# A change to a kernel

A Trainium2 kernel in raw Bass for eight cores. Each change is traced through the code before it is run; then its result is given, and at the end why.

## The inputs

The reference program's inputs, by name, type and shape, before any split over the cores:

~~~text
L0_attn_a_x: float32 [8, 2048, 1024]
L0_attn_a_Wq: float32 [1024, 1024]
L0_attn_a_Wk: float32 [1024, 1024]
L0_attn_a_Wv: float32 [1024, 1024]
L0_attn_b_norm1_w: float32 [1024]
L0_attn_b_Wq: float32 [1024, 1024]
L0_attn_b_Wk: float32 [1024, 1024]
L0_attn_b_Wv: float32 [1024, 1024]
L0_attn_b_beta_w: float32 [1024, 1]
L0_attn_b_beta_b: float32 [1]
L0_attn_b_Wo: float32 [1024, 1024]
L0_attn_b_alpha_logit: float32 [1024]
L0_attn_b_norm2_w: float32 [1024]
L0_attn_b_w_gate: float32 [1024, 2048]
L0_attn_b_w_up: float32 [1024, 2048]
L0_attn_b_w_down: float32 [2048, 1024]
L0_ffn_w_router: float32 [1024]
L0_ffn_W1: float32 [1024, 4096]
L0_ffn_b1: float32 [4096]
L0_ffn_W2: float32 [4096, 1024]
L0_ffn_b2: float32 [1024]
~~~

## The kernel

This version passes the check below. Parts that the changes do not touch are left out, as marked.

~~~python
import numpy as np
import ml_dtypes
from contextlib import ExitStack
import concourse.bass as bass
import concourse.mybir as mybir
from concourse.bass_utils import run_bass_kernel_spmd
F32 = mybir.dt.float32
BF16 = mybir.dt.bfloat16
I32 = mybir.dt.int32
AF = mybir.ActivationFunctionType
ALU = mybir.AluOpType
AX = mybir.AxisListType.X
BF = ml_dtypes.bfloat16
P = 128
B = 8
T = 2048
D = 1024
# ... lines 18 to 21 left out
NT = T // P
ND = D // P
# ... lines 24 to 29 left out
def build_consts():
# ... lines 31 to 35 left out
    ii = np.arange(P)[None, :]
# ... lines 37 to 42 left out
    c['nlater'] = (T - 1 - tok).astype(np.float32)
    c['nident16'] = (-np.eye(P, dtype=np.float32)).astype(BF)
    c['eps_ln'] = np.full((P, 1), 1e-05, dtype=np.float32)
    c['eps_rms'] = np.full((P, 1), 1e-06, dtype=np.float32)
# ... lines 47 to 49 left out
SIGNALS = [
    [('a_wv0', 16), ('ab_xrl0', 64), ('ab_m_dmm', 32)],
    [('a_wv1', 16), ('ab_xrl1', 64), ('ab_m_xadd', 64)],
    [('a_wq', 16), ('ab_vecs', 80), ('ab_wg0', 16)],
    [('a_wk', 16), ('ab_wv_ld', 16), ('ab_wu0', 16)],
# ... lines 55 to 70 stand in the diff
    [('a_qev', 16), ('ab_wos', 1)],
    [('a_stat', 32), ('ab_pmm', 64)],
    [('a_coef', 32), ('ab_pev', 64)],
# ... lines 74 to 151 left out
class Mem:
# ... lines 153 to 155 left out
    def sb(self, name, shape, dtype):
        return self.es.enter_context(self.nc.sbuf_tensor(name, list(shape), dtype))
    def ps(self, name, shape, dtype=F32):
        return self.es.enter_context(self.nc.psum_tensor(name, list(shape), dtype))
def build_nc():
# ... lines 161 to 163 left out
    wD = {}
    for nm, shape in [('aWq', [D, D]), ('aWk', [D, D]), ('aWv', [D, D]), ('f_router', [1, D]), ('fW1', [D, FF]), ('fb1', [P, FF // P]), ('fW2', [FF, D]), ('fb2', [1, D]), ('b_n1', [P, D // P]), ('bWq', [D, D]), ('bWk', [D, D]), ('bWv', [D, D]), ('b_betaw', [P, D // P]), ('b_betab', [1, 1]), ('bWo', [D, D]), ('b_alpha', [P, D // P]), ('b_n2', [P, D // P]), ('b_gate', [D, HID]), ('b_up', [D, HID]), ('b_down', [HID, D])]:
        wD[nm] = nc.dram_tensor(nm, shape, F32, kind='ExternalInput').ap()
    cD = {}
    for nm, arr in consts.items():
        dt = BF16 if arr.dtype == BF else F32
        cD[nm] = nc.dram_tensor('c_' + nm, list(arr.shape), dt, kind='ExternalInput').ap()
# ... lines 171 to 178 left out
def emit(b, consts, cD, wD, x_all, out, sel_dram, y_dram):
# ... lines 180 to 188 left out
    def sem(name):
        return handles[name]
    def at(name, count):
        return bases[name] + count
    def total(name):
        return totals[name]
    bc_reg = nc.gpsimd.alloc_register('bc_reg')
    bc2_reg = nc.gpsimd.alloc_register('bc2_reg')
    x_tok = b.sb('x_tok', (P, NT * D), F32)
    cS = {}
    for nm, arr in consts.items():
        dt = BF16 if arr.dtype == BF else F32
        cS[nm] = b.sb('cs_' + nm, arr.shape, dt)
    st = {nm: b.sb('st_' + nm, (P, NT), F32) for nm in ['rstd', 'nmr', 'rstd1']}
    ag2 = b.sb('st_ag2', (P, 2 * NT), F32)
# ... lines 204 to 221 left out
    bn12 = mv[:, 0:12 * NT]
    ab_v8, ab_rec8, ab_sq8 = (dotw[:, k * 2 * NT:(k + 1) * 2 * NT] for k in range(3))
    m_rec, m_score, m_dot, m_a1, m_a2, m_red = (coef[:, k * NT:(k + 1) * NT] for k in range(6))
# ... lines 225 to 244 stand in the diff
    def stage_psum(name):
        es_ps = ExitStack()
        pa = [es_ps.enter_context(nc.psum_tensor(f'{name}_a{i}', [P, 512], F32)) for i in range(6)]
# ... lines 248 to 262 stand in the diff
    def emit_attn_a():
        wv32 = at_kib('wv32', (P, ND * D), F32, 0)
        y_fm = at_kib('y_fm', (P, ND * T), BF16, 0)
        wq16 = at_kib('wq16', (P, ND * D), BF16, 32)
        wk16 = at_kib('wk16', (P, ND * D), BF16, 32)
        ring = at_kib('ring', (P, 2 * NSLOT * D), F32, 48)
        wvd = at_kib('wvd', (P, D), F32, 32)
        s_fm = at_kib('s_fm', (P, 2 * T), F32, 66)
        decay = at_kib('decay', (P, T), F32, 100)
        wvs_bc = at_kib('wvs_bc', (P, D), F32, 112)
        ownln = at_kib('ownln', (P, D), BF16, 116)
        ownfm = at_kib('ownfm', (P, D), BF16, 118)
        y16 = at_kib('y16', (P, D), BF16, 120)
# ... lines 276 to 298 left out
        def attn_a_sync(s):
            for h in range(2):
                s.dma_start(out=wv32[:, 4 * h * D:4 * (h + 1) * D].rearrange('p (k n) -> p k n', k=4),
                            in_=wD['aWv'].rearrange('(k p) n -> p k n', p=P)[:, 4 * h:4 * h + 4, :]).then_inc(sem(f'a_wv{h}'), 16)
            for u in range(NUNIT):
                if u >= NSLOT:
                    old = u - NSLOT
                    s.wait_ge(sem('a_ymm'), at('a_ymm', old + 1))
                    if old % 4 == 0:
                        s.wait_ge(sem('a_ownln'), at('a_ownln', old // 4 + 1))
# ... lines 309 to 313 left out
        def attn_a_gpsimd(g):
            g.reg_mov(bc_reg, T // 2 - 1)
            g.reg_mov(bc2_reg, T - 1)
            for nm in consts:
                g.dma_start(out=cS[nm][:, :], in_=cD[nm]).then_inc(sem('ld_c'), 16)
            g.wait_ge(sem('a_wvmm'), at('a_wvmm', 1))
            g.dma_start(out=wq16[:, :].rearrange('p (k n) -> p k n', k=ND),
                        in_=wD['aWq'].rearrange('(k p) n -> p k n', p=P)).then_inc(sem('a_wq'), 16)
            for gi in range(NGRP):
                g.wait_ge(sem('a_coef'), at('a_coef', gi + 1))
                for j in range(4):
# ... lines 325 to 327 left out
                    g.tensor_scalar(out=diag_of(n), in0=cS['ident32'][:, :], scalar1=coef[:, n:n + 1], scalar2=1.0,
                                    op0=ALU.mult, op1=ALU.mult).then_inc(sem('a_diag'), 1)
            g.wait_ge(sem('a_qmm'), at('a_qmm', NT))
# ... lines 331 to 338 stand in the diff
                tt = c + side * (NT // 2)
                g.wait_ge(sem('a_prod'), at('a_prod', i + 1))
                if i >= 4:
                    g.wait_ge(sem(f'a_xadd{i % 4}'), at(f'a_xadd{i % 4}', 16 * (i // 4)))
                g.dma_start(out=x_tok[:, tt * D:(tt + 1) * D], in_=x_all[0, tt * P:(tt + 1) * P, :],
                            accum_op=ALU.add).then_inc(sem(f'a_xadd{i % 4}'), 16)
                if i == 7:
                    g.dma_start(out=mod_buf[0]['w1'][:, :].rearrange('p (k n) -> p k n', k=ND),
                                in_=wD['fW1'].rearrange('(k p) n -> p k n', p=P)[:, :, 0:D]).then_inc(sem('v0_ldw1'), 16)
                if i == 11:
                    g.dma_start(out=mod_buf[0]['w2'][:, :].rearrange('p (k n) -> p k n', k=ND),
                                in_=wD['fW2'].rearrange('(k p) n -> p k n', p=P)[:, 0:ND, :]).then_inc(sem('v0_ldw2'), 16)
        @blk.scalar
        def attn_a_scalar(s):
            def stats(gi):
# ... lines 354 to 362 left out
                for q, j in enumerate(js):
                    n = 4 * gi + j
                    ii = s.activation(out=scr_s[:, q * D:(q + 1) * D], in_=x_tile(n), func=AF.Square, scale=-1.0 / 32.0,
                                      bias=mv[:, 2 * n:2 * n + 1], accum_out=mv[:, 2 * n + 1:2 * n + 2])
                ii.then_inc(sem('a_stat'), 1)
            def own_norm(tt):
# ... lines 369 to 375 left out
                s.activation(out=ownln[:, :], in_=x_tile(B * tt), func=AF.Identity, scale=orst[:, tt:tt + 1],
                             bias=onmr[:, tt:tt + 1]).then_inc(sem('a_ownln'), 1)
# ... lines 378 to 389 left out
            ii.then_inc(sem('a_wvsum_s'), 1)
# ... lines 391 to 397 left out
            for i in range(NT):
# ... lines 399 to 406 left out
                s.activation(out=scr_s[:, D:2 * D], in_=x_tok[:, tt * D:(tt + 1) * D], func=AF.Square, scale=-1.0 / 32.0,
                             bias=ag2[:, 2 * tt:2 * tt + 1], accum_out=ag2[:, 2 * tt + 1:2 * tt + 2]).then_inc(sem('a_tstat'), 1)
        @blk.tensor
        def attn_a_tensor(t):
# ... lines 411 to 415 left out
            ii.then_inc(sem('a_wvmm'), 1)
# ... lines 417 to 428 left out
            def own_project(tt):
                t.wait_ge(sem('a_ownln'), at('a_ownln', tt + 1))
                if tt >= 1:
                    t.wait_ge(sem('a_ownev'), at('a_ownev', tt))
                for dt in range(ND):
                    ii = t.transpose(out=trq[:, dt * P:(dt + 1) * P], in_=ownln[:, dt * P:(dt + 1) * P],
                                     identity=cS['ident16'][:, :])
# ... lines 436 to 448 left out
            def y_transpose(tt):
# ... lines 450 to 452 left out
                for dt in range(ND):
                    ii = t.transpose(out=try_[:, dt * P:(dt + 1) * P], in_=y16[:, dt * P:(dt + 1) * P],
                                     identity=cS['ident16'][:, :])
# ... lines 456 to 478 left out
        def attn_a_vector(v):
# ... lines 480 to 534 left out
            v.wait_ge(sem('a_wvsum_s'), at('a_wvsum_s', 1))
            v.wait_ge(sem('ld_c'), at('ld_c', total('ld_c')))
# ... lines 537 to 541 left out
            v.wait_ge(sem('a_wvmm'), at('a_wvmm', 1))
# ... lines 543 to 562 left out
            v.memset(decay[:, :], GAMMA)
            v.drain()
            def router_dot(i):
# ... lines 566 to 574 stand in the diff
                v.tensor_tensor_scan(out=sc[:, 1:T], data0=decay[:, 1:T], data1=mps[c % 2][:, 1:T], initial=0.0,
                                     op0=ALU.mult, op1=ALU.add).then_inc(sem('a_scan'), 1)
# ... lines 577 to 579 left out
                for side in range(2):
                    tt = c + side * (NT // 2)
                    v.tensor_tensor(out=x_tok[:, tt * D:(tt + 1) * D], in0=x_tok[:, tt * D:(tt + 1) * D],
                                    in1=sc[:, side::2], op=ALU.mult).then_inc(sem('a_prod'), 1)
# ... lines 584 to 588 left out
    def bn_tile_hook(v, tt):
        v.drain()
        v.bn_stats(bn12[:, 12 * tt:12 * tt + 6], x_tok[:, tt * D:tt * D + 512])
        v.bn_stats(bn12[:, 12 * tt + 6:12 * tt + 12], x_tok[:, tt * D + 512:(tt + 1) * D])
    def emit_mod(inv):
        V = f'v{inv}_'
        NQ4 = FF // D
# ... lines 596 to 601 stand in the diff
        selv = sel_dram.ap()
        xn32 = xn.bitcast(F32)
        xni = xn.bitcast(I32)
        meta_w = xn32[:, :].rearrange('p (tt e) -> p tt e', tt=NT)[:, :, 513]
        meta_i = xni[:, :].rearrange('p (tt e) -> p tt e', tt=NT)[:, :, 512]
        sel_i = sel_tok.bitcast(I32)[:, :].rearrange('p (c e) -> p c e', c=8)[:, :, 512]
        sel_w = sel_tok.bitcast(F32)[:, :].rearrange('p (c e) -> p c e', c=8)[:, :, 513]
        es_ps = ExitStack()
        bc = es_ps.enter_context(nc.psum_tensor(V + 'bc', [P, T], F32))
        rk = es_ps.enter_context(nc.psum_tensor(V + 'rk', [P, 512], F32))
        selps = [es_ps.enter_context(nc.psum_tensor(V + f'selps{i}', [P, D], BF16)) for i in range(2)]
        es_ps.close()
        es_ps = ExitStack()
# ... lines 615 to 618 left out
        def mod_gpsimd(g):
            for tt in range(NT):
                g.wait_ge(sem(V + 'idx'), at(V + 'idx', tt // 4 + 1))
                g.wait_ge(sem(V + 'xn'), at(V + 'xn', tt + 1))
# ... lines 623 to 625 left out
            for q in range(1, NQ4):
                g.wait_ge(sem(V + 'h1mm'), at(V + 'h1mm', 16 * q))
                g.dma_start(out=w1[:, :].rearrange('p (k n) -> p k n', k=ND),
                            in_=wD['fW1'].rearrange('(k p) n -> p k n', p=P)[:, :, q * D:(q + 1) * D]).then_inc(sem(V + 'ldw1'), 16)
                g.wait_ge(sem(V + 'h2mm'), at(V + 'h2mm', 16 * q))
                g.dma_start(out=w2[:, :].rearrange('p (k n) -> p k n', k=ND),
                            in_=wD['fW2'].rearrange('(k p) n -> p k n', p=P)[:, q * ND:(q + 1) * ND, :]).then_inc(sem(V + 'ldw2'), 16)
            if inv == 0:
                g.wait_ge(sem(V + 'h1mm'), at(V + 'h1mm', 64))
                g.dma_start(out=bwk[:, :].rearrange('p (k n) -> p k n', k=ND), in_=wD['bWk'].rearrange('(k p) n -> p k n', p=P)).then_inc(sem('ab_wk_ld'), 16)
# ... lines 636 to 664 left out
            v.reciprocal(out=m_rec[:, :], in_=m_rec[:, :]).then_inc(sem(V + 'inv'), 1)
# ... lines 666 to 687 left out
                ii.then_inc(sem(V + 'cmp'), 1)
# ... lines 689 to 724 left out
        def mod_scalar(s):
            s.wait_ge(sem(V + 'inv'), at(V + 'inv', 1))
# ... lines 727 to 730 left out
            for tt in range(NT):
                s.activation(out=xn[:, tt * SELW:tt * SELW + D], in_=x_tok[:, tt * D:(tt + 1) * D], func=AF.Identity,
                             scale=st['rstd'][:, tt:tt + 1], bias=st['nmr'][:, tt:tt + 1]).then_inc(sem(V + 'xn'), 1)
            for tt in range(NT):
                s.activation(out=x_tok[:, tt * D:(tt + 1) * D], in_=x_tok[:, tt * D:(tt + 1) * D], func=AF.Identity,
                             scale=st['rstd1'][:, tt:tt + 1], bias=st['nmr'][:, tt:tt + 1]).then_inc(sem(V + 'xln'), 1)
            s.wait_ge(sem('ld_fb1'), at('ld_fb1', 16))
            s.wait_ge(sem(V + 'meta'), at(V + 'meta', 1))
            for n in range(64):
# ... lines 740 to 742 left out
                s.activation(out=h1q[:, ft * D + h * 512:ft * D + (h + 1) * 512], in_=h1ps[n % 4][:, :], func=AF.Gelu_apprx_tanh,
                             bias=fb1_s[:, q * 8 + ft:q * 8 + ft + 1]).then_inc(sem(V + 'gelu'), 1)
            for rt in range(8):
                s.wait_ge(sem(V + 'h2ev'), at(V + 'h2ev', 48 + 2 * rt + 2))
                s.activation(out=acc[:, rt * D:(rt + 1) * D], in_=acc[:, rt * D:(rt + 1) * D], func=AF.Identity,
                             scale=w_sel[:, rt:rt + 1]).then_inc(sem(V + 'fin'), 1)
        @blk.tensor
        def mod_tensor(t):
# ... lines 751 to 760 left out
                t.wait_ge(sem(V + 'cmp'), at(V + 'cmp', J + 1))
# ... lines 762 to 767 left out
            for c in range(8):
# ... lines 769 to 771 left out
                for dt in range(ND):
                    ii = t.transpose(out=selps[c % 2][:, dt * P:(dt + 1) * P], in_=sel_tok[:, c * SELW + dt * P:c * SELW + (dt + 1) * P],
                                     identity=cS['ident16'][:, :])
# ... lines 775 to 806 left out
    ab_rstd = bstat[:, 32:48]
    ab_ms = bstat[:, 48:64]
# ... lines 809 to 815 left out
    ab_s1 = yag[:, 48:64]
    ab_e1 = yag[:, 64:80]
    n1w = yag[:, 0:8]
# ... lines 819 to 829 stand in the diff
        v_fm = at_kib('v_fm', (P, ND * T), BF16, 0)
        q_fm = at_kib('q_fm', (P, ND * T), BF16, 0)
        u_tok = at_kib('u_tok', (P, NT * D), BF16, 34)
        h_fm = at_kib('h_fm', (P, ND * T), BF16, 66)
        gq3 = at_kib('gq3', (P, 16384), BF16, 66)
        k_fm = at_kib('k_fm', (P, ND * T), BF16, 98)
        inv_mt = at_kib('inv_mt', (P, NT * P), BF16, 130)
        rot_b = at_kib('rot_b', (P, 2 * D), BF16, 130)
        xt16 = x_tok.bitcast(BF16)
# ... lines 839 to 864 left out
        def fm_sb(buf, sb, dt, lo=0, hi=512):
# ... lines 866 to 893 left out
            return lst[il * n // 4:(il + 1) * n // 4]
        def tile_no(kind, I, j):
# ... lines 896 to 901 stand in the diff
            g.dma_start(out=n1w, in_=wD['b_n1']).then_inc(sem(V + 'vecs'), 16)
            g.dma_start(out=n2w, in_=wD['b_n2']).then_inc(sem(V + 'vecs'), 16)
            g.dma_start(out=alph, in_=wD['b_alpha']).then_inc(sem(V + 'vecs'), 16)
            g.dma_start(out=btw, in_=wD['b_betaw']).then_inc(sem(V + 'vecs'), 16)
            g.dma_start(out=swv_tmp[0:1, 0:1], in_=wD['b_betab']).then_inc(sem(V + 'vecs'), 16)
            g.wait_ge(sem(V + 'hem'), at(V + 'hem', 4))
            g.dma_start(out=bwo.rearrange('p (k n) -> p k n', k=ND), in_=wD['bWo'].rearrange('(k p) n -> p k n', p=P)).then_inc(sem(V + 'wo_ld'), 16)
            g.wait_ge(sem(V + 'hem'), at(V + 'hem', 8))
            g.dma_start(out=bwq.rearrange('p (k n) -> p k n', k=ND), in_=wD['bWq'].rearrange('(k p) n -> p k n', p=P)).then_inc(sem(V + 'wq_ld'), 16)
        @blk.sync
        def attn_b_sync(s):
            s.wait_ge(sem('v0_sadd'), at('v0_sadd', 128))
            xv_ = x_tok[:, :].rearrange('p (tt d) -> p tt d', tt=NT)
# ... lines 915 to 917 left out
            for i in range(NT):
                if i % 4 == 0:
                    if i < 8:
                        s.wait_ge(sem(V + 'pmm'), at(V + 'pmm', 32 * (i // 4 + 1)))
                    else:
                        s.wait_ge(sem(V + 'omm'), at(V + 'omm', i))
                if i >= 4:
                    s.wait_ge(sem(V + 'xl'), at(V + 'xl', i - 3))
                s.dma_start(out=x_tok[:, i * D:(i + 1) * D], in_=y_dram[i * P:(i + 1) * P, :]).then_inc(sem(V + f'xrl{i % 4}'), 16)
        @blk.vector
        def attn_b_vector(v):
# ... lines 929 to 1001 left out
            for g, kind, lev in INV:
# ... lines 1003 to 1008 left out
                                    in1=cS['ident16'][:, :].unsqueeze(1).to_broadcast([P, 4, P]), op=ALU.add).then_inc(sem(V + 'invTe'), 1)
# ... lines 1010 to 1015 left out
                else:
                    v.wait_ge(sem(V + 'invC'), at(V + 'invC', k))
                    v.drain()
                    v.tensor_tensor(out=inv_mt[:, cols], in0=bankC[:, :], in1=inv_mt[:, cols], op=ALU.add).then_inc(sem(V + 'invCe'), 1)
# ... lines 1020 to 1027 left out
            def qk_evict(I, j):
# ... lines 1029 to 1032 left out
                if j >= 4 * I:
                    ii = v.tensor_tensor(out=dst[:, jj * P:(jj + 1) * P], in0=bankQ[:, jj * P:(jj + 1) * P],
                                         in1=cS['mask_jle'][:, :], op=ALU.mult)
# ... lines 1036 to 1039 left out
                ii.then_inc(sem(V + 'tev1'), 1)
            def o_add(i):
                v.wait_ge(sem(V + 'xl'), at(V + 'xl', i + 1))
                v.wait_ge(sem(V + 'omm'), at(V + 'omm', i + 1))
                for h in range(2):
                    lo = i * D + h * 512
# ... lines 1046 to 1051 stand in the diff
            for i in range(NT):
# ... lines 1053 to 1058 stand in the diff
                v.wait_ge(sem(V + 'umm0'), at(V + 'umm0', i + 1))
                v.tensor_copy(u_tok[:, i * D:i * D + 512], w_ps(i, 0)[:, :]).then_inc(sem(V + 'uev0'), 1)
                if i >= 1:
                    o_add(i - 1)
# ... lines 1063 to 1068 stand in the diff
            def norm_sqrt(g):
                s.wait_ge(sem(V + 'rec'), at(V + 'rec', g + 1))
                s.activation(out=ab_sq8[:, 8 * g:8 * g + 8], in_=ab_rec8[:, 8 * g:8 * g + 8], func=AF.Sqrt).then_inc(sem(V + 'sq'), 1)
            def h_tile(tt):
# ... lines 1073 to 1076 left out
                s.activation(out=rot_b[:, tt % 2 * D:(tt % 2 + 1) * D], in_=x_tok[:, tt * D:(tt + 1) * D], func=AF.Identity,
                             scale=asc[:, tt:tt + 1], bias=bsc[:, tt:tt + 1]).then_inc(sem(V + 'hem'), 1)
            def k_evict(n):
                sb, c = divmod(n, ND)
                s.wait_ge(sem(V + 'kmm'), at(V + 'kmm', n + 1))
                s.activation(out=fm_sb(k_fm, sb, c), in_=pj[n % 4][:, :], func=AF.Identity).then_inc(sem(V + 'kev'), 1)
# ... lines 1083 to 1085 left out
            for g in range(4):
                for u in range(8):
# ... lines 1088 to 1090 left out
                    if g == 3 and u == 1:
# ... lines 1092 to 1094 left out
                        s.activation(out=ab_beta[:, :], in_=bank[2][:, 0:NT], func=AF.Sigmoid, bias=ab_bb[:, 0:1]).then_inc(sem(V + 'beta'), 1)
# ... lines 1096 to 1100 left out
            for n in range(64):
                s.wait_ge(sem(V + 'pmm'), at(V + 'pmm', n + 1))
                if n < 32:
                    tt, h = divmod(n, 2)
                    ii = s.activation(out=u_tok[:, tt * D + h * 512:tt * D + (h + 1) * 512], in_=pj[n % 4][:, :], func=AF.Identity,
                                      scale=ab_kn[:, tt:tt + 1])
                else:
                    sb, c = divmod(n - 32, ND)
                    ii = s.activation(out=fm_sb(q_fm, sb, c), in_=pj[n % 4][:, :], func=AF.Identity)
                ii.then_inc(sem(V + 'pev'), 1)
            def g_evict(I, j):
                lo = (max(-1, j - 4 * I) + 1) * P
                n = tile_no('g', I, j)
                s.wait_ge(sem(V + 'tmm0'), at(V + 'tmm0', n + 1))
                s.activation(out=g_tile(I, j)[:, lo:512], in_=bankG[:, lo:512], func=AF.Identity).then_inc(sem(V + 'tev0'), 1)
            for kind, I, j in tiles_of(0):
                if kind == 'g':
                    g_evict(I, j)
            for i in range(NT):
# ... lines 1120 to 1125 stand in the diff
                s.wait_ge(sem(V + 'umm1'), at(V + 'umm1', i + 1))
                s.activation(out=u_tok[:, i * D + 512:(i + 1) * D], in_=w_ps(i, 1)[:, :], func=AF.Identity).then_inc(sem(V + 'uev1'), 1)
                s.wait_ge(sem(V + f'xrl{i % 4}'), at(V + f'xrl{i % 4}', 16 * (i // 4 + 1)))
                s.activation(out=x_tok[:, i * D:(i + 1) * D], in_=x_tok[:, i * D:(i + 1) * D], func=AF.Identity, scale=ab_s1[:, i:i + 1],
                             bias=ab_nb[:, i:i + 1]).then_inc(sem(V + 'xl'), 1)
# ... lines 1131 to 1136 stand in the diff
                t.wait_ge(sem(V + 'hem'), at(V + 'hem', tt + 1))
                if tt >= 2:
                    t.wait_ge(sem(V + 'hev'), at(V + 'hev', tt - 1))
                for dt in range(ND):
                    ii = t.transpose(out=htr[tt % 2][:, dt * P:(dt + 1) * P], in_=rot_b[:, tt % 2 * D + dt * P:tt % 2 * D + (dt + 1) * P],
                                     identity=cS['ident16'][:, :])
# ... lines 1143 to 1241 left out
            def kq_tile(kind, I, j):
# ... lines 1243 to 1245 left out
                lo = (jj + 1) * P if kind == 'g' else max(0, jj) * P
# ... lines 1247 to 1277 left out
            def o_row(i):
# ... lines 1279 to 1281 left out
                t.wait_ge(sem(V + 'tev1'), at(V + 'tev1', tile_no('q', I, 4 * I + 3) + 1))
# ... lines 1283 to 1287 left out
                ii.then_inc(sem(V + 'omm'), 1)
# ... lines 1289 to 1292 left out
            for i in range(NT):
                if i >= 1:
                    w_last(i)
# ... lines 1296 to 1304 stand in the diff
                        t.wait_ge(sem(V + 'tev0'), at(V + 'tev0', tile_no('g', I1, 4 * I1 + 2) + 1))
                        w_first(i + 1)
                        for x in lst[2:]:
                            kq_tile(*x)
                    else:
                        for x in lst[2:]:
                            kq_tile(*x)
                        t.wait_ge(sem(V + 'tev0'), at(V + 'tev0', tile_no('g', I1, 4 * I1 + 2) + 1))
# ... lines 1313 to 1316 left out
    def emit_mlp():
        V = 'ab_'
        NTB = NT // 4
# ... lines 1320 to 1354 stand in the diff
                        fi = gidx * ND + ft
                        v.wait_ge(sem(V + 'm_umm'), at(V + 'm_umm', fi + 1))
                        v.wait_ge(sem(V + 'm_sil'), at(V + 'm_sil', fi + 1))
                        v.drain()
                        ii = v.tensor_tensor(out=prod_t[:, ft * 512:(ft + 1) * 512], in0=psA[2 + ft % 2][:, 0:512], in1=gate_t[:, ft * 512:(ft + 1) * 512], op=ALU.mult)
                        ii.then_inc(sem(V + 'm_pev'), 1)
                    for ttl in range(4):
                        v.wait_ge(sem(V + 'm_dmm'), at(V + 'm_dmm', 4 * gidx + ttl + 1))
                        v.drain()
                        tt = tb * 4 + ttl
                        for nh in range(2):
                            src = psA[4 + ttl % 2][:, 0:512] if nh == 0 else psR[:, ttl % 2 * 512:ttl % 2 * 512 + 512]
# ... lines 1367 to 1411 stand in the diff
                            t.wait_ge(sem(V + 'm_sil'), at(V + 'm_sil', fi - 1))
# ... lines 1413 to 1418 stand in the diff
                            t.wait_ge(sem(V + 'm_pev'), at(V + 'm_pev', fi - 1))
# ... lines 1420 to 1425 stand in the diff
                        if di >= 2:
                            t.wait_ge(sem(V + 'm_xadd'), at(V + 'm_xadd', 2 * (di - 1)))
                        for nh in range(2):
                            dst = psA[4 + ttl % 2][:, 0:512] if nh == 0 else psR[:, ttl % 2 * 512:ttl % 2 * 512 + 512]
# ... lines 1430 to 1433 left out
        def mlp_gpsimd(g):
            def load_gate(fh):
                g.dma_start(out=wg_buf[:, :].rearrange('p (k n) -> p k n', k=ND), in_=wD['b_gate'].rearrange('(k p) n -> p k n', p=P)[:, :, fh * D:(fh + 1) * D]).then_inc(sem(V + f'wg{fh}'), 16)
            def load_up(fh):
                g.dma_start(out=wu_buf[:, :].rearrange('p (k n) -> p k n', k=ND), in_=wD['b_up'].rearrange('(k p) n -> p k n', p=P)[:, :, fh * D:(fh + 1) * D]).then_inc(sem(V + f'wu{fh}'), 16)
            def load_down(fh):
                g.dma_start(out=wd_buf[:, :].rearrange('p (k n) -> p k n', k=ND), in_=wD['b_down'].rearrange('(k p) n -> p k n', p=P)[:, fh * ND:(fh + 1) * ND, :]).then_inc(sem(V + f'wd{fh}'), 16)
            g.wait_ge(sem(V + 'omm'), at(V + 'omm', 12))
            g.wait_ge(sem(V + 'tmm0'), at(V + 'tmm0', total(V + 'tmm0')))
            g.wait_ge(sem(V + 'tmm1'), at(V + 'tmm1', total(V + 'tmm1')))
            load_up(0)
            load_down(0)
# ... lines 1446 to 1455 stand in the diff
            load_up(1)
# ... lines 1457 to 1471 stand in the diff
_CACHE = {}
def kernel(L0_attn_a_x, L0_attn_a_Wq, L0_attn_a_Wk, L0_attn_a_Wv, L0_attn_b_norm1_w, L0_attn_b_Wq, L0_attn_b_Wk, L0_attn_b_Wv, L0_attn_b_beta_w, L0_attn_b_beta_b, L0_attn_b_Wo, L0_attn_b_alpha_logit, L0_attn_b_norm2_w, L0_attn_b_w_gate, L0_attn_b_w_up, L0_attn_b_w_down, L0_ffn_w_router, L0_ffn_W1, L0_ffn_b1, L0_ffn_W2, L0_ffn_b2):
# ... lines 1474 to 1482 left out
    for c in range(B):
        m = dict(common)
# ... lines 1485 to 1488 left out
~~~

## The check

Each version is built for the chip and then run in the instruction-level simulator with its race detector on. The run must end, and the outputs must be finite and agree with the reference within bounds. A version can fail by a data race, a semaphore race, a deadlock, NaN or inf, wrong values, a read of memory that it has not written, or a refusal by the build. The simulator fills memory that was never written with NaN and refuses most reads of bytes that still belong to an earlier tile.

## Change 1, to the kernel above

~~~diff
--- before.py
+++ after.py
@@ -55,16 +55,16 @@
     [('a_wvsum_v', 1), ('ab_xrl2', 64), ('ab_m_sil', 64)],
     [('a_wvsum_s', 1), ('ab_xrl3', 64), ('ab_m_hem', 16)],
     [('a_wvdiag', 1), ('ab_asig', 1), ('ab_m_htr', 16)],
-    [('a_wvmm', 1), ('ab_hem', 16), ('ab_m_hev', 32)],
-    [('a_ld0', 128), ('ab_htr', 16), ('ab_m_rstd', 1)],
-    [('a_ld1', 128), ('ab_hev', 16), ('ab_m_ms', 1)],
+    [('a_wvmm', 1), ('ab_hem', 16), ('ab_m_hev', 16)],
+    [('a_ld0', 128), ('ab_htr', 16), ('ab_m_rstd', 5)],
+    [('a_ld1', 128), ('ab_hev', 16), ('ab_m_ms', 5)],
     [('a_ld2', 128), ('ab_bmm', 1), ('ab_m_gmm', 64)],
     [('a_ld3', 128), ('ab_bbv', 1), ('ab_m_umm', 64)],
     [('a_ld4', 128), ('ab_beta', 1), ('ab_m_pev', 64)],
-    [('a_ld5', 128), ('ab_vmm', 8), ('ab_wgs0', 1)],
-    [('a_ld6', 128), ('ab_vscan', 8), ('ab_wgs1', 1)],
-    [('a_ld7', 128), ('ab_kmm', 32), ('ab_wus0', 1)],
-    [('a_ownln', 16), ('ab_kev', 32), ('ab_wus1', 1)],
+    [('a_ld5', 128), ('ab_vmm', 8)],
+    [('a_ld6', 128), ('ab_vscan', 8)],
+    [('a_ld7', 128), ('ab_kmm', 32)],
+    [('a_ownln', 16), ('ab_kev', 32)],
     [('a_owntr', 16), ('ab_dgmm', 4)],
     [('a_ownev', 16), ('ab_ssv', 1)],
     [('a_qmm', 16), ('ab_P0', 1)],
@@ -225,20 +225,20 @@
     arena = (nc.sbuf_base + 31) // 32 * 32
     def at_kib(name, shape, dtype, kib):
         return nc.alloc_sbuf_tensor_at(name, list(shape), dtype, offset=arena + int(kib * 1024))
-    xfm16 = at_kib('xln_fm', (P, ND * T), BF16, 32)
+    xfm16 = at_kib('xln_fm', (P, ND * T), BF16, 98)
     wg_buf = at_kib('wg_buf', (P, ND * D), BF16, 66)
     xb16 = at_kib('gate_prod', (P, 8192), BF16, 82)
-    wu_buf = at_kib('wu_buf', (P, ND * D), BF16, 98)
+    wu_buf = at_kib('wu_buf', (P, ND * D), BF16, 16)
     wd_buf = at_kib('wd_buf', (P, ND * D), BF16, 0)
-    rot_ = at_kib('rot', (P, 2 * D), BF16, 116)
-    xln_rot = [rot_[:, 0:D], rot_[:, D:2 * D]]
     dot_scr = at_kib('dot_scr', (P, 2 * D), BF16, 116)
-    r_bc = at_kib('r_bc', (P, D), F32, 120)
-    b2_bc = at_kib('b2_bc', (P, D), F32, 124)
+    m_rot = [at_kib('m_rot0', (P, D), BF16, 32), at_kib('m_rot1', (P, D), BF16, 134.25)]
+    dot_scrs = [[dot_scr[:, 0:D], dot_scr[:, D:2 * D]], [m_rot[0][:, :], m_rot[1][:, :]]]
+    r_bcs = [at_kib('r_bc', (P, D), F32, 120), at_kib('r_bc1', (P, D), F32, 130.25)]
+    b2_bcs = [at_kib('b2_bc', (P, D), F32, 124), at_kib('b2_bc1', (P, D), F32, 84)]
     bwk = at_kib('bwk', (P, ND * D), BF16, 34)
     bwv = at_kib('bwv', (P, ND * D), BF16, 50)
     MOD_AT = [dict(xn=0, acc=0, sel_fm=34, w1=50, sel_tok=66, h1q=66, w2=84, sdg=100, cmp=108),
-              dict(xn=32, acc=32, sel_fm=81, w1=16, sel_tok=64.25, h1q=64.25, w2=98, sdg=0, cmp=8)]
+              dict(xn=98, acc=98, sel_fm=0, w1=34, sel_tok=66, h1q=66, w2=50, sdg=16, cmp=24)]
     MOD_SHAPE = dict(xn=((P, NT * SELW), BF16), acc=((P, 8 * D), F32), sel_fm=((P, ND * D), BF16), w1=((P, ND * D), BF16),
                      sel_tok=((P, 8 * SELW), BF16), h1q=((P, 8 * D), BF16), w2=((P, ND * D), BF16), sdg=((P, T), F32), cmp=((P, 2 * T), BF16))
     mod_buf = [{nm: at_kib(f'm{inv}_{nm}', MOD_SHAPE[nm][0], MOD_SHAPE[nm][1], kib) for nm, kib in MOD_AT[inv].items()} for inv in range(2)]
@@ -248,15 +248,15 @@
         pr = es_ps.enter_context(nc.psum_tensor(f'{name}_r', [P, 1024], F32))
         es_ps.close()
         return pa, pr
-    def center_router(v):
+    def center_router(v, r_bc):
         v.tensor_reduce(out=m_red[:, 0:1], in_=r_bc[:, :], axis=AX, op=ALU.add)
         v.drain()
         v.tensor_scalar(out=m_red[:, 0:1], in0=m_red[:, 0:1], scalar1=-1.0 / D, scalar2=None, op0=ALU.mult)
         v.drain()
         v.tensor_scalar(out=r_bc[:, :], in0=r_bc[:, :], scalar1=m_red[:, 0:1], scalar2=None, op0=ALU.add)
         v.drain()
-    def router_dot_tile(v, tt, i):
-        v.scalar_tensor_tensor(out=dot_scr[:, i % 2 * D:(i % 2 + 1) * D], in0=x_tok[:, tt * D:(tt + 1) * D], scalar=1.0, in1=r_bc[:, :],
+    def router_dot_tile(v, inv, tt, i):
+        v.scalar_tensor_tensor(out=dot_scrs[inv][i % 2], in0=x_tok[:, tt * D:(tt + 1) * D], scalar=1.0, in1=r_bcs[inv][:, :],
                                op0=ALU.mult, op1=ALU.mult, accum_out=m_dot[:, tt:tt + 1])
         if i % 2 == 1:
             v.drain()
@@ -331,8 +331,8 @@
             g.dma_start(out=wk16[:, :].rearrange('p (k n) -> p k n', k=ND),
                         in_=wD['aWk'].rearrange('(k p) n -> p k n', p=P)).then_inc(sem('a_wk'), 16)
             g.wait_ge(sem('a_ytr'), at('a_ytr', NT))
-            g.dma_start(out=r_bc[:, :], in_=wD['f_router'][0, :].partition_broadcast(P)).then_inc(sem('v0_ldr'), 16)
-            g.dma_start(out=b2_bc[:, :], in_=wD['fb2'][0, :].partition_broadcast(P)).then_inc(sem('v0_ldb2'), 16)
+            g.dma_start(out=r_bcs[0][:, :], in_=wD['f_router'][0, :].partition_broadcast(P)).then_inc(sem('v0_ldr'), 16)
+            g.dma_start(out=b2_bcs[0][:, :], in_=wD['fb2'][0, :].partition_broadcast(P)).then_inc(sem('v0_ldb2'), 16)
             g.dma_start(out=fb1_s[:, :], in_=wD['fb1']).then_inc(sem('ld_fb1'), 16)
             for i in range(NT):
                 c, side = divmod(i, 2)
@@ -566,9 +566,9 @@
                 c, side = divmod(i, 2)
                 tt = c + side * (NT // 2)
                 v.wait_ge(sem(f'a_xadd{i % 4}'), at(f'a_xadd{i % 4}', 16 * (i // 4 + 1)))
-                router_dot_tile(v, tt, i)
+                router_dot_tile(v, 0, tt, i)
             v.wait_ge(sem('v0_ldr'), at('v0_ldr', 16))
-            center_router(v)
+            center_router(v, r_bcs[0])
             for c in range(ND):
                 sc = s_fm[:, (c % 2) * T:(c % 2 + 1) * T]
                 v.wait_ge(sem('a_mmm'), at('a_mmm', c + 1))
@@ -596,6 +596,7 @@
         L = mod_buf[inv]
         xn, acc, sel_fm, sel_tok, h1q, w1, w2 = (L[k] for k in ('xn', 'acc', 'sel_fm', 'sel_tok', 'h1q', 'w1', 'w2'))
         sdg, cmp_ = L['sdg'], L['cmp']
+        b2_bc = b2_bcs[inv]
         mean_f = -32.0 if inv == 0 else -1.0
         dst = y_dram if inv == 0 else out
         dst_ap = y_dram.ap() if inv == 0 else out
@@ -819,11 +820,43 @@
     n2w = yag[:, 8:16]
     alph = yag[:, 16:24]
     btw = yag[:, 24:32]
-    def scale_rows_by(v, buf, gcol, nblk, width, done):
-        for dt in range(nblk):
-            ii = v.tensor_scalar(out=buf[:, dt * width:(dt + 1) * width], in0=buf[:, dt * width:(dt + 1) * width], scalar1=gcol[:, dt:dt + 1], scalar2=None, op0=ALU.mult)
+    es_mtr = ExitStack()
+    es_mtr.enter_context(nc.psum_tensor('ab_mpad', [P, T], F32))
+    mtr = [es_mtr.enter_context(nc.psum_tensor(f'ab_mtr{i}', [P, D], BF16)) for i in range(2)]
+    es_mtr.close()
+    def m_group_sums(v, lo, hi):
         v.drain()
-        v.tensor_copy(buf[0:1, 0:1], buf[0:1, 0:1]).then_inc(sem(done), 1)
+        for tt in range(lo, hi):
+            v.bn_aggr(ag2[:, 2 * tt:2 * tt + 2], bn12[:, 12 * tt:12 * tt + 12])
+        v.drain()
+        v.tensor_tensor(out=ab_ms[:, lo:hi], in0=ag2[:, 2 * lo:2 * hi:2], in1=ag2[:, 2 * lo:2 * hi:2], op=ALU.mult)
+        v.drain()
+        v.scalar_tensor_tensor(out=ab_ms[:, lo:hi], in0=ag2[:, 2 * lo + 1:2 * hi:2], scalar=1e-06, in1=ab_ms[:, lo:hi],
+                               op0=ALU.add, op1=ALU.add)
+        v.drain()
+        v.reciprocal(out=ab_ms[:, lo:hi], in_=ab_ms[:, lo:hi]).then_inc(sem('ab_m_ms'), 1)
+    def m_group_root(s, lo, hi):
+        s.wait_ge(sem('ab_m_ms'), at('ab_m_ms', (8, 12, 14, 15, 16).index(hi) + 1))
+        s.activation(out=ab_rstd[:, lo:hi], in_=ab_ms[:, lo:hi], func=AF.Sqrt).then_inc(sem('ab_m_rstd'), 1)
+        s.drain()
+    def m_normalize(s, tt):
+        if tt >= 2:
+            s.wait_ge(sem('ab_m_htr'), at('ab_m_htr', tt - 1))
+        s.activation(out=m_rot[tt % 2][:, :], in_=x_tok[:, tt * D:(tt + 1) * D], func=AF.Identity,
+                     scale=ab_rstd[:, tt:tt + 1]).then_inc(sem('ab_m_hem'), 1)
+    def m_transpose(t, tt):
+        t.wait_ge(sem('ab_m_hem'), at('ab_m_hem', tt + 1))
+        if tt >= 2:
+            t.wait_ge(sem('ab_m_hev'), at('ab_m_hev', tt - 1))
+        for dt in range(ND):
+            ii = t.transpose(out=mtr[tt % 2][:, dt * P:(dt + 1) * P], in_=m_rot[tt % 2][:, dt * P:(dt + 1) * P],
+                             identity=cS['ident16'][:, :])
+        ii.then_inc(sem('ab_m_htr'), 1)
+    def m_evict(v, tt):
+        v.wait_ge(sem('ab_m_htr'), at('ab_m_htr', tt + 1))
+        v.tensor_tensor(out=xfm16[:, :].rearrange('p (dt t) -> p dt t', dt=ND)[:, :, tt * P:(tt + 1) * P],
+                        in0=mtr[tt % 2][:, :].rearrange('p (dt t) -> p dt t', dt=ND),
+                        in1=n2w.unsqueeze(2).to_broadcast([P, ND, P]), op=ALU.mult).then_inc(sem('ab_m_hev'), 1)
     def emit_attnb():
         V = 'ab_'
         NSB = 4
@@ -896,6 +929,8 @@
             if kind == 'g':
                 return sum(4 * k + 3 for k in range(I)) + j
             return sum(4 * k + 4 for k in range(I)) + j
+        M_TILES = {12: ((), (0, 1)), 13: ((2, 3), (4, 5)), 14: ((6, 7), (8, 9)), 15: ((10, 11), (12, 13))}
+        M_GROUP = {7: (0, 8), 11: (8, 12), 13: (12, 14), 14: (14, 15), 15: (15, 16)}
         INV = [(g, kind, lev) for g in range(4) for kind, lev in [('T', 0)] + [x for lev in range(1, 7) for x in (('A', lev), ('C', lev))]]
         @blk.gpsimd
         def attn_b_gpsimd(g):
@@ -1046,6 +1081,8 @@
                     ii = v.tensor_tensor(out=x_tok[:, lo:lo + 512], in0=o_ps[h][:, :], in1=x_tok[:, lo:lo + 512], op=ALU.add)
                 ii.then_inc(sem(V + 'oev'), 1)
                 bn_tile_hook(v, i)
+                if i in M_GROUP:
+                    m_group_sums(v, *M_GROUP[i])
             for kind, I, j in tiles_of(0):
                 if kind == 'q':
                     qk_evict(I, j)
@@ -1053,6 +1090,8 @@
                 v.wait_ge(sem(V + 'wmm0'), at(V + 'wmm0', i + 1))
                 v.tensor_copy(u_tok[:, i * D:i * D + 512], w_ps(i, 0)[:, :]).then_inc(sem(V + 'wev0'), 1)
                 lst = row_tiles(i)
+                for tt in M_TILES.get(i, ((), ()))[0]:
+                    m_evict(v, tt)
                 for kind, I, j in lst[0:2]:
                     if kind == 'q':
                         qk_evict(I, j)
@@ -1063,6 +1102,8 @@
                 for kind, I, j in lst[2:]:
                     if kind == 'q':
                         qk_evict(I, j)
+                for tt in M_TILES.get(i, ((), ()))[1]:
+                    m_evict(v, tt)
             o_add(NT - 1)
         @blk.scalar
         def attn_b_scalar(s):
@@ -1120,6 +1161,10 @@
                 s.wait_ge(sem(V + 'wmm1'), at(V + 'wmm1', i + 1))
                 s.activation(out=u_tok[:, i * D + 512:(i + 1) * D], in_=w_ps(i, 1)[:, :], func=AF.Identity).then_inc(sem(V + 'wev1'), 1)
                 lst = row_tiles(i)
+                if i - 2 in M_GROUP:
+                    m_group_root(s, *M_GROUP[i - 2])
+                for tt in M_TILES.get(i, ((), ()))[1]:
+                    m_normalize(s, tt)
                 for kind, I, j in lst[0:2]:
                     if kind == 'g':
                         g_evict(I, j)
@@ -1131,6 +1176,8 @@
                 for kind, I, j in lst[2:]:
                     if kind == 'g':
                         g_evict(I, j)
+                for tt in M_TILES.get(i + 1, ((), ()))[0]:
+                    m_normalize(s, tt)
         @blk.tensor
         def attn_b_tensor(t):
             def h_transpose(tt):
@@ -1296,9 +1343,16 @@
                 lst = row_tiles(i)
                 for x in lst[0:2]:
                     kq_tile(*x)
+                for tt in M_TILES.get(i, ((), ()))[0]:
+                    m_transpose(t, tt)
                 if i >= 1:
                     o_row(i - 1)
                 u_solve(i)
+                if i == 12:
+                    t.wait_ge(sem(V + 'tev0'), at(V + 'tev0', total(V + 'tev0')))
+                    t.wait_ge(sem(V + 'tev1'), at(V + 'tev1', total(V + 'tev1')))
+                for tt in M_TILES.get(i, ((), ()))[1]:
+                    m_transpose(t, tt)
                 if i + 1 < NT:
                     I1 = (i + 1) // 4
                     if i + 1 < 4 or (i + 1) % 4:
@@ -1320,35 +1374,18 @@
         psA, psR = stage_psum('mlp')
         @blk.vector
         def mlp_vector(v):
-            v.drain()
-            for tt in range(NT):
-                ii = v.bn_aggr(ag2[:, 2 * tt:2 * tt + 2], bn12[:, 12 * tt:12 * tt + 12])
-            v.drain()
-            v.tensor_tensor(out=ab_ms[:, :], in0=ag2[:, 0::2], in1=ag2[:, 0::2], op=ALU.mult)
-            v.drain()
-            v.tensor_tensor(out=ab_ms[:, :], in0=ab_ms[:, :], in1=ag2[:, 1::2], op=ALU.add).then_inc(sem(V + 'm_ms'), 1)
-            hfm = xfm16[:, :].rearrange('p (dt t) -> p dt t', dt=ND)
-            for tt in range(NT):
-                v.wait_ge(sem(V + 'm_htr'), at(V + 'm_htr', tt + 1))
-                for h in range(2):
-                    v.tensor_copy(hfm[:, 4 * h:4 * h + 4, tt * P:(tt + 1) * P], psA[4 + h][:, 0:512].rearrange('p (dt t) -> p dt t', dt=4)).then_inc(sem(V + 'm_hev'), 1)
+            for tt in range(14, NT):
+                m_evict(v, tt)
             def block_stats(tb):
                 for tt in range(4 * tb, 4 * tb + 4):
                     v.wait_ge(sem(V + f'pk{tt % 4}'), at(V + f'pk{tt % 4}', 16 * (tt // 4 + 1)))
                     v.bn_stats(bn12[:, 12 * tt:12 * tt + 6], x_tok[:, tt * D:tt * D + 512])
                     v.bn_stats(bn12[:, 12 * tt + 6:12 * tt + 12], x_tok[:, tt * D + 512:(tt + 1) * D])
-                    router_dot_tile(v, tt, tt)
+                    router_dot_tile(v, 1, tt, tt)
                 v.drain()
                 for tt in range(4 * tb, 4 * tb + 4):
                     v.bn_aggr(ag2[:, 2 * tt:2 * tt + 2], bn12[:, 12 * tt:12 * tt + 12])
             for fh in range(2):
-                v.wait_ge(sem(V + f'wg{fh}'), at(V + f'wg{fh}', 16))
-                if fh == 0:
-                    v.wait_ge(sem(V + 'm_hev'), at(V + 'm_hev', 2 * NT))
-                v.drain()
-                scale_rows_by(v, wg_buf, n2w, ND, D, V + f'wgs{fh}')
-                v.wait_ge(sem(V + f'wu{fh}'), at(V + f'wu{fh}', 16))
-                scale_rows_by(v, wu_buf, n2w, ND, D, V + f'wus{fh}')
                 for tb in range(NTB):
                     gidx = fh * NTB + tb
                     for ft in range(ND):
@@ -1367,45 +1404,34 @@
                             v.tensor_tensor(out=x_tok[:, tt * D + nh * 512:tt * D + (nh + 1) * 512], in0=src, in1=x_tok[:, tt * D + nh * 512:tt * D + (nh + 1) * 512], op=ALU.add).then_inc(sem(V + 'm_xadd'), 1)
                     if fh == 1 and tb == 0:
                         v.wait_ge(sem('v1_ldr'), at('v1_ldr', 16))
-                        center_router(v)
+                        center_router(v, r_bcs[1])
                     if fh == 1 and tb >= 1:
                         block_stats(tb - 1)
             block_stats(NTB - 1)
         @blk.scalar
         def mlp_scalar(s):
-            s.wait_ge(sem(V + 'm_ms'), at(V + 'm_ms', total(V + 'm_ms')))
-            s.activation(out=ab_rstd[:, :], in_=ab_ms[:, :], func=AF.Ln, bias=cS['eps_rms'][:, :])
-            s.drain()
-            s.activation(out=ab_rstd[:, :], in_=ab_rstd[:, :], func=AF.Exp, scale=-0.5).then_inc(sem(V + 'm_rstd'), 1)
-            s.drain()
-            for tt in range(NT):
-                if tt >= 2:
-                    s.wait_ge(sem(V + 'm_hev'), at(V + 'm_hev', 2 * (tt - 1)))
-                s.activation(out=xln_rot[tt % 2], in_=x_tok[:, tt * D:(tt + 1) * D], func=AF.Identity, scale=ab_rstd[:, tt:tt + 1]).then_inc(sem(V + 'm_hem'), 1)
+            m_group_root(s, 14, 15)
+            m_normalize(s, 14)
             for fh in range(2):
                 for tb in range(NTB):
                     gidx = fh * NTB + tb
                     for ft in range(ND):
                         fi = gidx * ND + ft
+                        if fi == 4:
+                            m_group_root(s, 15, 16)
+                            m_normalize(s, 15)
                         s.wait_ge(sem(V + 'm_gmm'), at(V + 'm_gmm', fi + 1))
                         s.drain()
                         ii = s.activation(out=gate_t[:, ft * 512:(ft + 1) * 512], in_=psA[ft % 2][:, 0:512], func=AF.Silu)
                         ii.then_inc(sem(V + 'm_sil'), 1)
         @blk.tensor
         def mlp_tensor(t):
-            for tt in range(NT):
-                t.wait_ge(sem(V + 'm_hem'), at(V + 'm_hem', tt + 1))
-                if tt >= 1:
-                    t.wait_ge(sem(V + 'm_hev'), at(V + 'm_hev', 2 * tt))
-                for dt in range(ND):
-                    ii = t.matmul(psA[4 + dt // 4][:, dt % 4 * P:(dt % 4 + 1) * P], lhsT=xln_rot[tt % 2][:, dt * P:(dt + 1) * P], rhs=cS['ident16'][:, :], start=True, stop=True)
-                ii.then_inc(sem(V + 'm_htr'), 1)
             for fh in range(2):
-                t.wait_ge(sem(V + f'wgs{fh}'), at(V + f'wgs{fh}', 1))
-                t.wait_ge(sem(V + f'wus{fh}'), at(V + f'wus{fh}', 1))
-                t.wait_ge(sem(V + f'wd{fh}'), at(V + f'wd{fh}', 16))
+                t.wait_ge(sem(V + f'wg{fh}'), at(V + f'wg{fh}', 16))
                 for tb in range(NTB):
                     gidx = fh * NTB + tb
+                    if fh == 0:
+                        t.wait_ge(sem(V + 'm_hev'), at(V + 'm_hev', 4 * tb + 4))
                     for ft in range(ND):
                         fi = gidx * ND + ft
                         if fi >= 2:
@@ -1413,6 +1439,11 @@
                         for dt in range(ND):
                             ii = t.matmul(psA[ft % 2][:, 0:512], lhsT=wg_buf[:, dt * D + ft * P:dt * D + (ft + 1) * P], rhs=xfm16[:, dt * T + tb * 512:dt * T + (tb + 1) * 512], start=dt == 0, stop=dt == ND - 1)
                         ii.then_inc(sem(V + 'm_gmm'), 1)
+                    if gidx == 0:
+                        for tt in range(14, NT):
+                            m_transpose(t, tt)
+                    if tb == 0:
+                        t.wait_ge(sem(V + f'wu{fh}'), at(V + f'wu{fh}', 16))
                     for ft in range(ND):
                         fi = gidx * ND + ft
                         if fi >= 2:
@@ -1420,6 +1451,10 @@
                         for dt in range(ND):
                             ii = t.matmul(psA[2 + ft % 2][:, 0:512], lhsT=wu_buf[:, dt * D + ft * P:dt * D + (ft + 1) * P], rhs=xfm16[:, dt * T + tb * 512:dt * T + (tb + 1) * 512], start=dt == 0, stop=dt == ND - 1)
                         ii.then_inc(sem(V + 'm_umm'), 1)
+                    if tb == 0:
+                        t.wait_ge(sem(V + f'wd{fh}'), at(V + f'wd{fh}', 16))
+                    if gidx == 0:
+                        t.wait_ge(sem(V + 'm_hev'), at(V + 'm_hev', NT))
                     t.wait_ge(sem(V + 'm_pev'), at(V + 'm_pev', gidx * ND + ND))
                     for ttl in range(4):
                         di = 4 * gidx + ttl
@@ -1446,10 +1481,12 @@
             g.wait_ge(sem(V + 'wmm0'), at(V + 'wmm0', NT))
             g.wait_ge(sem(V + 'wmm1'), at(V + 'wmm1', NT))
             load_gate(0)
-            g.dma_start(out=r_bc[:, :], in_=wD['f_router'][0, :].partition_broadcast(P)).then_inc(sem('v1_ldr'), 16)
-            g.dma_start(out=b2_bc[:, :], in_=wD['fb2'][0, :].partition_broadcast(P)).then_inc(sem('v1_ldb2'), 16)
+            g.wait_ge(sem(V + 'omm'), at(V + 'omm', NT))
+            g.dma_start(out=r_bcs[1][:, :], in_=wD['f_router'][0, :].partition_broadcast(P)).then_inc(sem('v1_ldr'), 16)
             g.dma_start(out=mod_buf[1]['w1'][:, :].rearrange('p (k n) -> p k n', k=ND),
                         in_=wD['fW1'].rearrange('(k p) n -> p k n', p=P)[:, :, 0:D]).then_inc(sem('v1_ldw1'), 16)
+            g.dma_start(out=mod_buf[1]['w2'][:, :].rearrange('p (k n) -> p k n', k=ND),
+                        in_=wD['fW2'].rearrange('(k p) n -> p k n', p=P)[:, 0:ND, :]).then_inc(sem('v1_ldw2'), 16)
             g.wait_ge(sem(V + 'm_gmm'), at(V + 'm_gmm', 8 * NTB))
             load_gate(1)
             g.wait_ge(sem(V + 'm_umm'), at(V + 'm_umm', 8 * NTB))
@@ -1457,15 +1494,12 @@
             g.wait_ge(sem(V + 'm_dmm'), at(V + 'm_dmm', 4 * NTB))
             load_down(1)
             for tt in range(NT):
-                if tt == 12:
-                    g.wait_ge(sem(V + 'm_umm'), at(V + 'm_umm', 16 * NTB))
-                    g.dma_start(out=mod_buf[1]['w2'][:, :].rearrange('p (k n) -> p k n', k=ND),
-                                in_=wD['fW2'].rearrange('(k p) n -> p k n', p=P)[:, 0:ND, :]).then_inc(sem('v1_ldw2'), 16)
                 g.wait_ge(sem(V + 'm_xadd'), at(V + 'm_xadd', 2 * (NT + tt + 1)))
                 if tt >= 4:
                     g.wait_ge(sem(V + f'pk{tt % 4}'), at(V + f'pk{tt % 4}', 16 * (tt // 4)))
                 g.dma_start(out=x_tok[:, tt * D:(tt + 1) * D], in_=y_dram[tt * P:(tt + 1) * P, :],
                             accum_op=ALU.add).then_inc(sem(V + f'pk{tt % 4}'), 16)
+            g.dma_start(out=b2_bcs[1][:, :], in_=wD['fb2'][0, :].partition_broadcast(P)).then_inc(sem('v1_ldb2'), 16)
     emit_attnb()
     emit_mlp()
     emit_mod(1)
~~~

### Trace

Step 1. Hunks in order.
- SIGNALS: `ab_m_hev` 32→16, `ab_m_rstd` and `ab_m_ms` 1→5; `ab_wgs*`, `ab_wus*` dropped.
- Arena: `xfm16` to 98, `wu_buf` to 16; `m_rot` at 32 and 134.25; second `r_bc` at 130.25; second `b2_bc` at 84; `MOD_AT[1]` moved.
- `center_router` and `router_dot_tile` take a buffer or index; callers and the `v0` loads follow; `emit_mod` picks `b2_bcs[inv]`.
- `scale_rows_by` removed; `mtr` PSUM pair behind a 4-bank pad; helpers `m_group_sums`, `m_group_root`, `m_normalize`, `m_transpose`, `m_evict`.
- attn_b: `M_TILES`, `M_GROUP`; vector sums and evicts, scalar roots and normalizes, PE transposes, all inside the row loop but the last sum, which comes right after it.
- mlp: vector evicts 14, 15; norm weight no longer scaled into the weights; scalar does the last two groups; PE waits on the raw loads and `m_hev`.
- gpsimd: new `omm` wait, w2 load earlier, `b2` load last.

Step 2. Arena spans in KiB. `xfm16` 98..130, `wg_buf` 66..82, `xb16` 82..98, `wu_buf` 16..32, `wd_buf` 0..16. In mod 1: w1 34..50, w2 50..66, sel_fm 0..16, sdg 16..24, cmp 24..32, acc 98..130. SELW is not printed; the metadata columns 512 and 513 need at least 1028 bf16, so xn ends at 130.125 or later, and at 1028 it stays below `r_bc1` at 130.25. `b2_bc1` 84..88 is inside `xb16`; its load follows the wait for `m_xadd` 2*(16+15+1)=64, the last add. That closes it. The total SBUF use cannot be formed, since several allocations are left out.

Step 3. Does `m_evict` overwrite live `k_fm` (98..130)? The first evict is tile 0 at the end of vector row 12. PE has by then waited `tev0` and `tev1` totals and issued `m_transpose(0)`, whose `m_htr` the vector awaits. The printed `kq_tile` work has ended. Matmuls complete in program order, so the PE reads precede. w1 and w2 at 34..66 replace `u_tok`; both follow `omm` NT, the last row's read of it. Both close.

Step 4. PSUM. The pad holds banks 0-3; each `mtr` is 1024 bf16 = 2 KiB, so banks 4 and 5, the same as `psA[4]` and `psA[5]`. Which attn_b banks these are is left out; the `tev` waits fit `bankG` and `bankQ`. In mlp the down matmuls wait for `m_hev` NT, and that follows `o_add(15)` on the vector queue. Gate matmuls touch banks 0 and 1; whether `o_ps` lies there is not printed.

Step 5. Operands. The transposes write bf16 for bf16 input, 8×128 contiguous even-length runs, legal. `m_evict` reads one PSUM tensor and one broadcast SBUF tensor, legal on the vector engine.

Step 6. Group order. `m_ms` increments come from `o_add` of rows 7, 11, 13, 14, 15: five, matching the constant. `m_group_root` runs at scalar rows 9, 13, 15, then twice in mlp: five. The lookup `(8, 12, 14, 15, 16).index(hi) + 1` gives 1..5. Tile 0 needs group (0,8), rooted at row 9; tile 8 at row 14 needs group (8,12), rooted at 13; tile 12 at row 15 needs (12,14), rooted just before. Values are in place. Reciprocal then Sqrt equals the old exp(-0.5 ln).

Step 7. Deadlock by hand. Row 12: scalar emits hem 1, 2; PE transposes 0, 1; vector evicts them at row end. Scalar row end: `m_normalize(2)` needs `m_htr` 1, given. Row 13: PE transpose 2 needs hem 3 and hev 1, both from row 12's end. Row 15: the root waits `m_ms` 3, from `o_add(13)` in vector row 14, which needs `omm` 14 from PE row 14. Mlp: scalar at fi 4 waits `m_ms` 5, from `o_add(15)`; PE transposes 14, 15 after eight gate tiles, needing hem 16, given at fi 4. Counting each name alone, no cycle.

Step 8. Each name is not alone. SIGNALS puts several names in one row, and `at` returns `bases[name] + count`, so names in a row appear to share one counter with stacked bases. The code that builds `handles` and `bases` is left out, but this is what a base added to a count expresses. Each row is then safe where the earlier name is complete before the later one begins. The moved signals:
- `ab_m_hev` after `ab_hem`: hem ends with the norm-1 tiles. Safe.
- `ab_m_rstd` after `ab_htr`, `ab_m_ms` after `ab_hev`: both are finished before the row loop. Safe.
- `ab_m_htr` after `ab_asig` (1): early. Safe.
- `ab_m_hem` after `ab_xrl3` (64): `xrl3` counts the x reloads of tiles 3, 7, 11 and 15.

Step 9. When does `xrl3` finish? Sync issues tile 15 after `omm` 12 and `xl` 12 (`i - 3`). `xl` 12 comes at the end of scalar row 11. Scalar awaits this DMA only in row 15, with `at('ab_xrl3', 64)` = 1+64 = 65. The first `m_hem` increment is in scalar row 12, before that row's own `xrl0` wait. Nothing printed there orders it after tile 15's landing. Before the change, `m_hem` came in mlp, after every `xl`, so the row was safe.

Step 10. Values. At the row 12 start the counter is 1+48 = 49, with tile 15's 16 increments arriving at any time. Scalar adds tiles 0..3 in row 12, 4..7 in 13, 8..11 in 14, and 12, 13 in row 15 before the `xrl3` wait: 14 increments. That wait for 65 needs 49+14+2, so two of the DMA's sixteen increments can suffice. The Trainium skill's DMA page says only the full 16 means the data has landed. The read of `x_tok` tile 15 can thus be early.

Step 11. Does the backpressure from PE remove this? PE waits `m_hem` 1 as 65+1 = 66, which with at most two outstanding normalizes (hem 1, 2) needs at least 63 of `xrl3`'s 64. So in practice PE holds until almost all of the DMA has landed, and `m_normalize(2)` cannot run first. This corrects step 10: the scalar cannot bank 14 increments against an unlanded DMA. The PE wait for 66 remains: it can be met by 64+1 or by 63+2, so different increments meet it, and the DMA increments are unordered with the scalar's two. The semaphore race stands, though the data usually would be right.

Step 12. Remaining: gpsimd's wu load at 16..32 follows `omm` 12 and the `tmm` totals, after which `q_fm` is dead. What else attn_b keeps at 32..34, where `m_rot0` lands, is not printed.

Step 13. Ranking. The first fault to be met is in row 12: `ab_m_hem` starts on the counter where `ab_xrl3` still has a DMA in flight. It follows from program order on any schedule that a detector checks by ordering. Bank placement and the 32..34 gap are only unknown. The forecast is a semaphore race.

Verdict before the run: it fails with a semaphore race (chance of passing: 8 in 100).

### Result

The version failed with a semaphore race.

~~~text
SemaphoreRace: PE (I-9676) waits for semaphore $105 a_wvsum_s >= 66, which can be met by Activation (I-6532) (incremented it to 50), Activation (I-6533) (incremented it to 51), SP (I-5409) (incremented it to 67) and also by Activation (I-6532) (incremented it to 50), SP (I-5409) (incremented it to 67): on hardware the wait may pass after either.
~~~

## Trying a fix

Steps 8 to 11 found this. Semaphore $105 holds `a_wvsum_s`, `ab_xrl3` and `ab_m_hem`; the 66 is PE's `m_transpose(0)`, 50 and 51 are normalizes 0 and 1, 67 follows SP's tile 15 reload. `ab_m_hem` needs a row already finished, such as scalar's own `ab_kev`.

~~~diff
--- before.py
+++ after.py
@@ -54,5 +54,5 @@
     [('a_wk', 16), ('ab_wv_ld', 16), ('ab_wu0', 16)],
     [('a_wvsum_v', 1), ('ab_xrl2', 64), ('ab_m_sil', 64)],
-    [('a_wvsum_s', 1), ('ab_xrl3', 64), ('ab_m_hem', 16)],
+    [('a_wvsum_s', 1), ('ab_xrl3', 64)],
     [('a_wvdiag', 1), ('ab_asig', 1), ('ab_m_htr', 16)],
     [('a_wvmm', 1), ('ab_hem', 16), ('ab_m_hev', 16)],
@@ -65,5 +65,5 @@
     [('a_ld6', 128), ('ab_vscan', 8)],
     [('a_ld7', 128), ('ab_kmm', 32)],
-    [('a_ownln', 16), ('ab_kev', 32)],
+    [('a_ownln', 16), ('ab_kev', 32), ('ab_m_hem', 16)],
     [('a_owntr', 16), ('ab_dgmm', 4)],
     [('a_ownev', 16), ('ab_ssv', 1)],
~~~

All three names of the new row are raised by the scalar engine in program order, and `ab_kev` has all 32 before the row loop, so no foreign increment can meet a wait for `ab_m_hem`, whose base becomes 48. No semaphore or byte is added. The first message may have hidden a fault in the left-out bank placement, the 32 to 34 KiB gap or the rows of the moved `v1` loads; that is the main risk. Chance of passing: 72 in 100.

The patched version passed the check.

The pass confirms that the shared counter was the fault. The two moved lines cure it, since scalar alone raises every name on the new row; the patched version was not run on a chip. No overlap and no part of the change is given up. The cause's "needs a row already finished" is too strong: a row of its own would also serve. That `ab_kev` is complete before the row loop rests partly on left-out lines.

## Why change 1 failed

The rule comes from the code and is confirmed by the message: `at` returns `bases[name] + count`, so names in one row share a counter. The sharing adds no semaphore race when every increment of one name is ordered before the first of the next. Otherwise a wait can race if an increment that it did not count is ordered neither after the wait nor after the increments that it counted. Here normalize 1 is such an increment for PE's wait for 66. Before the change `m_hem` first rose in the mlp stage, after scalar had awaited every reload for its `xl`.

On a chip the sixteen DMA increments arrive singly. With one missing, 49+15+2 = 66 passes, and each later PE wait but the last can pass one short too. Scalar's wait for 65 in row 15 then sees 49+15+14 = 78, so it could read part of tile 15 stale. That needs one engine to lag for about three rows (not run). The DMA page describes this hazard of a shared semaphore.

The trace in hindsight. Steps 8 and 9 decided it, and step 11 found the exact wait.

Step 10 is false in "two of the DMA's sixteen increments can suffice". `m_normalize` waits for `m_htr`, and PE's waits keep scalar at most two ahead, so at least 15 of 16 must have arrived. Step 11 corrects this, but its "the scalar cannot bank 14 increments against an unlanded DMA" goes too far: with one of the sixteen increments missing the DMA has not fully landed, and scalar can still add all 14.

The stacking in step 8 was inferred, since the lines that build `bases` are left out; the message settles it. The pass of the patched version shows that the bank placement of step 4 and the 32..34 gap of step 12 do not trip the check.

To carry over. When a change moves a producer earlier in a kernel whose semaphores are reused in sequence, find its row in the table and check that every increment of the preceding name, DMA completions included, is ordered before the first new one. Where one is not, check for each wait on the row that every increment it does not count is ordered after the wait or after the increments that it counts.
